# A change to a kernel

A Trainium2 kernel in raw Bass for eight cores. Each change is traced through the code before it is run; then its result is given, and at the end why.

## The inputs

From the reference program:

~~~python
kernel_name = 'mk_adj_preln_d2_adj_r2_20bb8a'
~~~

The reference program's inputs, by name, type and shape, before any split over the cores:

~~~text
x: float32 [8, 1024, 128]
adj: float32 [1024, 1024]
L0_gnn_Ws: float32 [3, 128, 128]
L0_gnn_bias: float32 [128]
L1_gnn_weight_1: float32 [128, 128, 7]
~~~

## The kernel

This version passes the check below. Parts that the changes do not touch are left out, as marked.

~~~python
from contextlib import ExitStack
import concourse.bass as bass
from concourse import mybir
F32 = mybir.dt.float32
F16 = mybir.dt.float16
BF16 = mybir.dt.bfloat16
I32 = mybir.dt.int32
ALU = mybir.AluOpType
ACT = mybir.ActivationFunctionType
AX = mybir.AxisListType
CORES = 8
P = 128
EXPONENT = 0x7F800000
ONE_ULP = 1 << 23
BIAS = 127
LEAST_DEGREE = 2.0 ** -45
PART_LOG = 14
PART = 2.0 ** PART_LOG
H_SCALE = 2.0 ** 11
ONES_SCALE = 2.0 ** 30
ROW_ROOT = 32.5
EPS = 1e-5
SCALE_FIELD = 189
BATCHES = ((0, 1), (2,), (3,), (4, 5), (6, 7), (8,))
def build(nc, x, adj_t, w0, bias, w1, out):
    _, M, F = x.shape
    N = M * P
    HALF = N // 2
    Q = M // 2
    EXACT = (5, 6, 7)
    with ExitStack() as ctx:
        def sb(name, shape, dt=F32):
            return ctx.enter_context(nc.sbuf_tensor(name, shape, dt))
        def sem(name):
            return ctx.enter_context(nc.semaphore(name))
        A32 = sb("A32", [P, M, M, P])
        ATh = sb("ATh", [P, M, M, P], F16)
        ATl = sb("ATl", [P, M, M, P], F16)
        AZh = sb("AZh", [P, M, P], F16)
        AZl = sb("AZl", [P, M, P], F16)
        AZ32 = sb("AZ32", [P, len(EXACT), P])
        x_in = sb("x_in", [P, M, F])
        xb = sb("xb", [P, M, F])
        xn = sb("xn", [P, M, F])
        x2 = sb("x2", [P, M, F])
        R0 = sb("R0", [P, M, F])
        G = sb("G", [P, M, F])
        HW = sb("HW", [P, M, 2, F])
        HV = sb("HV", [P, M, 4, F])
        XV = sb("XV", [P, M, F])
        R = sb("R", [P, M, F])
# ... lines 52 to 56 left out
        wcat = [sb("w0_in", [P, 3, F]), sb("w1_in", [P, 7, F])]
        NB = [3, 4]
        Wh = [sb(f"Wh{i}", [P, NB[i] * F], F16) for i in range(2)]
        Wl = [sb(f"Wl{i}", [P, NB[i] * F], F16) for i in range(2)]
        bias_b = sb("bias_b", [P, F])
        ident = sb("ident", [P, P])
        ident_bf = sb("ident_bf", [P, P], BF16)
        ones_bf = sb("ones_bf", [P, P], BF16)
        ones_16 = sb("ones_16", [P, 1], F16)
        ones_up = sb("ones_up", [P, 1])
        ones_rows_bf = sb("ones_rows_bf", [5, P], BF16)
        idle_src = sb("idle_src", [P, 4 * P], BF16)
        seed = sb("seed", [P, 1])
        first_root = sb("first_root", [P, 1])
        bn6 = sb("bn6", [P, M, 6])
        moments = sb("moments", [P, M, 2])
        var, sd, r0, nt, nt2, rstd, shift = (sb(n, [P, M]) for n in "var sd r0 nt nt2 rstd shift".split())
        gmax = sb("gmax", [P, M + 1])
        gmax_bf = gmax[:, :].bitcast(BF16).rearrange("p (m h) -> p m h", h=2)
        gpow, scale, back = (sb(n, [P, M + 1]) for n in "gpow scale back".split())
        deg_back = sb("deg_back", [P, M])
        root_in, root, positive, rinv0, rinv, d0, d1, d2, dp, dinv, drho, dr2 = (
            sb(n, [P, M]) for n in "root_in root positive rinv0 rinv d0 d1 d2 dp dinv drho dr2".split())
        zw0, zrow1, alpha0, alpha1, ev2, ev3, ev4 = (
            sb(n, [P, M]) for n in "zw0 zrow1 alpha0 alpha1 ev2 ev3 ev4".split())
        squares = sb("squares", [P, 5])
        squares_bf = squares[:, :].bitcast(BF16).rearrange("p (m h) -> p m h", h=2)
        fpow, frinv = sb("fpow", [P, 1]), sb("frinv", [P, 1])
        bcols, bcolp = sb("bcols", [P, 5]), sb("bcolp", [P, 5])
        bmax, bdiag, bound = sb("bmax", [5, 1]), sb("bdiag", [5, 5], BF16), sb("bound", [P, 5])
        wscale1, wback0, wback1, k0, c1k, dk = (
            sb(n, [P, 1]) for n in "wscale1 wback0 wback1 k0 c1k dk".split())
        c0, c0inv, c1, c1inv, c2, c2inv, c3, c3inv, c4, c4inv, grow, growp, growi, q2, q2p, q2i = (
            sb(n, [P, 1]) for n in
            "c0 c0inv c1 c1inv c2 c2inv c3 c3inv c4 c4inv grow growp growi q2 q2p q2i".split())
        def bank(name):
            return ctx.enter_context(nc.psum_tensor(name, [P, 512], F32))
        psY = [bank("psY0"), bank("psY1")]
        psT = [bank("psT0"), bank("psT1")]
        psW = [bank(f"psW{i}") for i in range(4)]
        Y_BANKS = (psY[0], psY[1], psT[1], psW[0], psW[1], psW[2], psW[3], psT[0])
        deg_ps = psY[0][:, 0:M]
        total_ps = psY[1][:, 0:M + 1]
        f_ps = psY[1][:, M + 1:M + 2]
        x_landed = [sem(f"x_landed{a}") for a in range(2)]
        adj_landed = [sem(f"adj_landed{k}") for k in range(M)]
        (w0_landed, w1_landed, bias_landed, out_landed, consts, ident_made, dve_step, w0_ready, w1_ready,
         gram, gram_max, total, scaled, at_hi, at_lo, zd_hi, zd_lo, zd_exact,
         ln_var, ln_sd, ln_shift, xn_act, xn_pool, xn_dve, xT_done, hT_hi, hT_lo,
         w_hi, w_lo, w1_scaled, g_done, hw_done, hw_copied, g_copied, degrees, root_in_ready, root_ready, f_col, f_sum, z_scale,
         b_squares, b_roots, b_cols, b_row_ps, b_row, b_bc_ps, b_bound_read,
         z_hi, z_lo, y_done, r_made, r0_done, xb_done, x2_done, hv_ps, hv_copied, xv_made,
         result_made) = (sem(n) for n in """w0_landed w1_landed bias_landed out_landed consts ident_made dve_step w0_ready
         w1_ready gram gram_max total scaled at_hi at_lo zd_hi zd_lo zd_exact
         ln_var ln_sd ln_shift xn_act xn_pool xn_dve xT_done hT_hi hT_lo
         w_hi w_lo w1_scaled g_done hw_done hw_copied g_copied degrees root_in_ready root_ready f_col f_sum z_scale
         b_squares b_roots b_cols b_row_ps b_row b_bc_ps b_bound_read
         z_hi z_lo y_done r_made r0_done xb_done x2_done hv_ps hv_copied xv_made result_made""".split())
        def half(a):
            return slice(a * HALF, (a + 1) * HALF)
        def node_tile(t):
            return slice(t * P, (t + 1) * P)
        def tiles(a):
            return range(a * Q, (a + 1) * Q)
        def in_bank(t):
            return slice((t % Q) * F, (t % Q + 1) * F)
        def g_tile(t):
            return psW[t // Q][:, in_bank(t)]
        def y_tile(p, t):
            if p == 2:
                return Y_BANKS[Q + t // 2][:, t % 2 * F:(t % 2 + 1) * F]
            return Y_BANKS[t][:, 0:F]
        def slot(r):
            return r + 1
        def batch_of(r):
            return [i for i, b in enumerate(BATCHES) if slot(r) in b][0]
        def y_count(p, t):
            return p * M + t + 1
        def z_ready(p, k):
            return p * M + k + 1
        def r_count(p, t):
            return {0: 0, 2: M, 3: 2 * M}[p] + t + 1
        def upper_half(ap):
            return ap.bitcast(BF16).rearrange("p (i h) -> p i h", h=2)[:, :, 1]
        block = ctx.enter_context(nc.Block())
        @block.sync
        def _(sp):
            sp.dma_start(x_in[:, 0:Q, :], x[:, 0:Q, :]).then_inc(x_landed[0], 16)
            sp.dma_start(wcat[0][:, :, :], w0).then_inc(w0_landed, 16)
            sp.dma_start(A32[:, 0, :, :].rearrange("p k i -> p (k i)"), adj_t[0]).then_inc(adj_landed[0], 16)
            sp.dma_start(x_in[:, Q:M, :], x[:, Q:M, :]).then_inc(x_landed[1], 16)
            for r in range(1, M):
                sp.dma_start(A32[:, r, :, :].rearrange("p k i -> p (k i)"), adj_t[r]).then_inc(adj_landed[r], 16)
            sp.dma_start(bias_b[:, :], bias.partition_broadcast(P)).then_inc(bias_landed, 16)
            sp.dma_start(wcat[1][:, :, :], w1).then_inc(w1_landed, 16)
# ... lines 152 to 156 left out
        def _(pool):
            nc.gpsimd.memset(ident[:, :], 0.0).then_inc(ident_made, 1)
            pool.wait_ge(ident_made, 1)
            nc.gpsimd.affine_select(out=ident[:, :], in_=ident[:, :], compare_op=ALU.not_equal, fill=1.0, base=0,
                                    pattern=[[-1, P]], channel_multiplier=1).then_inc(ident_made, 1)
            def zero_diagonal(out_ap, in_ap, done):
                nc.gpsimd.affine_select(out=out_ap, in_=in_ap, compare_op=ALU.not_equal, fill=0.0, base=0,
                                        pattern=[[-1, P]], channel_multiplier=1).then_inc(done, 1)
            def zero_hi(r):
                pool.wait_ge(at_hi, r + 1)
                zero_diagonal(AZh[:, r, :], ATh[:, r, r, :], zd_hi)
            def zero_lo(r):
                pool.wait_ge(at_lo, r + 1)
                zero_diagonal(AZl[:, r, :], ATl[:, r, r, :], zd_lo)
            def zero_exact(r):
                pool.wait_ge(adj_landed[r], 16)
                zero_diagonal(AZ32[:, EXACT.index(r), :], A32[:, r, r, :], zd_exact)
            pool.wait_ge(w0_landed, 16)
            nc.gpsimd.tensor_tensor(wcat[0][:, 1, :], wcat[0][:, 1, :], wcat[0][:, 0, :], ALU.subtract).then_inc(w0_ready, 1)
            pool.wait_ge(w0_ready, 1)
            nc.gpsimd.tensor_scalar(wcat[0][:, 0, :], wcat[0][:, 0, :], 2.0, 1.0, ALU.mult, ALU.mult).then_inc(w0_ready, 1)
            pool.wait_ge(ln_shift, 1)
            for t in (2, 3, 6, 7):
                nc.gpsimd.tensor_scalar(xn[:, t, :], x_in[:, t, :], rstd[:, t:t + 1], shift[:, t:t + 1],
                                        ALU.mult, ALU.add).then_inc(xn_pool, 1)
            zero_hi(0)
            zero_lo(0)
            zero_hi(1)
            zero_lo(1)
            zero_hi(2)
            zero_exact(5)
            zero_lo(2)
            zero_hi(3)
            zero_exact(6)
            zero_lo(3)
            zero_hi(4)
            zero_exact(7)
            zero_lo(4)
            pool.wait_ge(w1_landed, 16)
            nc.gpsimd.tensor_tensor(wcat[1][:, 0:3, :], wcat[1][:, 0:3, :], wcat[1][:, 4:7, :], ALU.add).then_inc(w1_ready, 1)
            for r in EXACT:
                zero_hi(r)
                zero_lo(r)
            pool.wait_ge(bias_landed, 16)
            for a in range(2):
                pool.wait_ge(x_landed[a], 16)
                nc.gpsimd.tensor_tensor(xb[:, a * Q:(a + 1) * Q, :], x_in[:, a * Q:(a + 1) * Q, :],
                                        bias_b[:, :].unsqueeze(1).broadcast_to([P, Q, F]), ALU.add).then_inc(xb_done, 1)
            for a in range(2):
                pool.wait_ge(hw_copied, 2 * (a + 1))
                pool.wait_ge(xb_done, a + 1)
                nc.gpsimd.tensor_tensor(R0[:, a * Q:(a + 1) * Q, :], xb[:, a * Q:(a + 1) * Q, :],
                                        HW[:, a * Q:(a + 1) * Q, 0, :], ALU.add).then_inc(r0_done, 1)
            for a in range(2):
                pool.wait_ge(ln_shift, 2 + a)
                t = tiles(a)[3]
                nc.gpsimd.tensor_scalar(xn[:, t, :], x2[:, t, :], rstd[:, t:t + 1], shift[:, t:t + 1],
                                        ALU.mult, ALU.add).then_inc(xn_pool, 1)
            for t in range(M):
                pool.wait_ge(x2_done, t + 1)
                pool.wait_ge(hv_copied, t + 1)
                nc.gpsimd.tensor_tensor(XV[:, t, :], x2[:, t, :], HV[:, t, 3, :], ALU.add).then_inc(xv_made, 1)
        @block.scalar
        def _(act):
            def deviation(call, s):
                act.wait_ge(ln_var, call + 1)
                nc.scalar.activation(sd[:, s], var[:, s], ACT.Sqrt).then_inc(ln_sd, 1)
            def normalise(call, src, ts):
                act.wait_ge(ln_shift, call + 1)
                for t in ts:
                    nc.scalar.activation(xn[:, t, :], src[:, t, :], ACT.Identity, scale=rstd[:, t:t + 1],
                                         bias=shift[:, t:t + 1]).then_inc(xn_act, 1)
            def adjacency_hi(r):
                act.wait_ge(adj_landed[r], 16)
                act.wait_ge(scaled, batch_of(r) + 1)
                nc.scalar.activation(ATh[:, r, :, :], A32[:, r, :, :], ACT.Copy,
                                     scale=scale[:, slot(r):slot(r) + 1]).then_inc(at_hi, 1)
            def transposed_hi(call, ps):
                act.wait_ge(xT_done, call + 1)
                nc.scalar.activation(hTh[:, half(call % 2)], ps[:, :], ACT.Relu).then_inc(hT_hi, 1)
            def weights_hi(layer, s):
                nc.scalar.activation(Wh[layer][:, :], wcat[layer][:, 0:NB[layer], :].rearrange("p k o -> p (k o)"),
                                     ACT.Copy, scale=s).then_inc(w_hi, 1)
            def split_hi(p, k, src, s):
                nc.scalar.activation(Zh[p % 2][:, k, :], src, ACT.Copy, scale=s).then_inc(z_hi, 1)
            def hw_to_sbuf(i):
                act.wait_ge(hw_done, i + 1)
                ps = psW[2 + i % 2][:, :].rearrange("p (t w f) -> p t w f", t=2, w=2)
                nc.scalar.activation(HW[:, 2 * i:2 * i + 2, :, :], ps, ACT.Copy, scale=wback0[:, :]).then_inc(hw_copied, 1)
            def hv_to_sbuf(t):
                act.wait_ge(hv_ps, t + 1)
                nc.scalar.activation(HV[:, t, :, :].rearrange("p v f -> p (v f)"), psY[t % 2][:, :], ACT.Copy,
                                     scale=wback1[:, :]).then_inc(hv_copied, 1)
            act.wait_ge(consts, 6)
            nc.scalar.activation(first_root[:, :], seed[:, :], ACT.Sqrt)
            act.wait_ge(ident_made, 2)
            nc.scalar.activation(ident_bf[:, :], ident[:, :], ACT.Copy).then_inc(ident_made, 1)
            adjacency_hi(0)
            deviation(0, slice(0, M))
            act.wait_ge(w0_ready, 2)
            weights_hi(0, scale[:, 0:1])
            normalise(0, x_in, (0, 1, 4, 5))
            adjacency_hi(1)
            transposed_hi(0, psW[2])
            adjacency_hi(2)
            transposed_hi(1, psW[3])
            for r in range(3, M - 1):
                adjacency_hi(r)
            act.wait_ge(root_in_ready, 1)
            nc.scalar.activation(root[:, :], root_in[:, :], ACT.Sqrt).then_inc(root_ready, 1)
            for a in range(2):
                act.wait_ge(g_done, (a + 1) * Q)
                nc.scalar.activation(G[:, a * Q:(a + 1) * Q, :].rearrange("p t f -> p (t f)"), psW[a][:, :], ACT.Copy,
                                     scale=wback0[:, :]).then_inc(g_copied, 1)
            act.wait_ge(z_scale, 1)
            for k in range(M):
                act.wait_ge(g_copied, k // Q + 1)
                split_hi(0, k, G[:, k, :], zw0[:, k:k + 1])
            adjacency_hi(M - 1)
            for i in range(Q):
                hw_to_sbuf(i)
            act.wait_ge(b_squares, 1)
            nc.scalar.activation(bcols[:, :], squares[:, :], ACT.Sqrt).then_inc(b_roots, 1)
            act.wait_ge(z_scale, 2)
            for t in range(M):
                act.wait_ge(r_made, r_count(0, t))
                split_hi(1, t, R[:, t, :], zrow1[:, t:t + 1])
            act.wait_ge(w1_scaled, 1)
            act.wait_ge(w1_ready, 1)
            weights_hi(1, wscale1[:, :])
            deviation(1, slice(0, Q))
            normalise(1, x2, tiles(0)[:1])
            transposed_hi(2, psT[1])
            act.wait_ge(z_scale, 3)
            hv_to_sbuf(0)
            deviation(2, slice(Q, M))
            act.wait_ge(hv_copied, 1)
            split_hi(2, 0, HV[:, 0, 0, :], c2[:, :])
            hv_to_sbuf(1)
            normalise(2, x2, tiles(1)[:1])
            act.wait_ge(hv_copied, 2)
            split_hi(2, 1, HV[:, 1, 0, :], c2[:, :])
            for t in range(2, M):
                hv_to_sbuf(t)
                if t == 2:
                    transposed_hi(3, psW[0])
                act.wait_ge(hv_copied, t + 1)
                split_hi(2, t, HV[:, t, 0, :], c2[:, :])
            for p, s in ((3, c3), (4, c4)):
                for t in range(M):
                    act.wait_ge(r_made, r_count(p - 1, t))
                    split_hi(p, t, R[:, t, :], s[:, :])
        @block.tensor
        def _(pe):
            def norm_transposes(call, ps):
                for t in tiles(call % 2):
                    last = nc.tensor.transpose(ps[:, in_bank(t)], xn[:, t, :], ident[:, :])
                last.then_inc(xT_done, 1)
            def gram_of(blocks, ps):
                for i, b in enumerate(blocks):
                    last = nc.tensor.matmul(ps, upper_half(b), upper_half(b), start=(i == 0), stop=(i == len(blocks) - 1))
                return last
            def gram_bank(s):
                b = [i for i, batch in enumerate(BATCHES) if s in batch][0]
                i = BATCHES[b].index(s)
                return psT[b % 2][:, i * P:(i + 1) * P]
            def adjacency_gram(r):
                pe.wait_ge(adj_landed[r], 16)
                gram_of([A32[:, r, k, :] for k in range(M)], gram_bank(slot(r))).then_inc(gram, 1)
            def batch_total(b):
                pe.wait_ge(gram_max, b + 1)
                s = slice(BATCHES[b][0], BATCHES[b][-1] + 1)
                nc.tensor.matmul(total_ps[:, s], ones_bf[:, :], gmax_bf[:, s, 1], start=True, stop=True).then_inc(total, 1)
            def weight_products(out_ps, h_tile, w, layer):
                h, l = hTh[:, node_tile(h_tile)], hTl[:, node_tile(h_tile)]
                nc.tensor.matmul(out_ps, h, Wh[layer][:, w], start=True, stop=False)
                nc.tensor.matmul(out_ps, h, Wl[layer][:, w], start=False, stop=False)
                return nc.tensor.matmul(out_ps, l, Wh[layer][:, w], start=False, stop=True)
            def split_degrees(r):
                pe.wait_ge(at_hi, r + 1)
                pe.wait_ge(at_lo, r + 1)
                others = [k for k in range(M) if k != r]
                for part in (ATh, ATl):
                    for k in others:
                        nc.tensor.matmul(deg_ps[:, r:r + 1], part[:, r, k, :], ones_16[:, :],
                                         start=(part is ATh and k == others[0]), stop=False)
                pe.wait_ge(zd_hi, r + 1)
                nc.tensor.matmul(deg_ps[:, r:r + 1], AZh[:, r, :], ones_16[:, :], start=False, stop=False)
                pe.wait_ge(zd_lo, r + 1)
                nc.tensor.matmul(deg_ps[:, r:r + 1], AZl[:, r, :], ones_16[:, :], start=False, stop=True).then_inc(degrees, 1)
            def exact_degrees(r):
                pe.wait_ge(adj_landed[r], 16)
                others = [k for k in range(M) if k != r]
                for k in others:
                    nc.tensor.matmul(deg_ps[:, r:r + 1], A32[:, r, k, :], ones_up[:, :], start=(k == others[0]), stop=False)
                pe.wait_ge(zd_exact, EXACT.index(r) + 1)
                nc.tensor.matmul(deg_ps[:, r:r + 1], AZ32[:, EXACT.index(r), :], ones_up[:, :], start=False,
                                 stop=True).then_inc(degrees, 1)
            def keep_clock_up(ps, n):
                for _ in range(n):
                    nc.tensor.matmul(ps[:, :], ident_bf[:, :], idle_src[:, :], start=True, stop=True)
            def first_products(t):
                weight_products(g_tile(t), t, slice(0, F), 0).then_inc(g_done, 1)
            def second_products(i):
                for t in (2 * i, 2 * i + 1):
                    last = weight_products(psW[2 + i % 2][:, t % 2 * 2 * F:(t % 2 + 1) * 2 * F], t, slice(F, 3 * F), 0)
                last.then_inc(hw_done, 1)
            def adjacency(p, t, k):
                if p < 2 and k == t:
                    return AZh[:, t, :], AZl[:, t, :]
                return ATh[:, t, k, :], ATl[:, t, k, :]
            def bank_free(p, t):
                if p == 0:
                    if t in (3, 4):
                        pe.wait_ge(g_copied, 2)
                    elif t in (5, 6):
                        pe.wait_ge(hw_copied, Q)
                    elif t == 7:
                        pe.wait_ge(b_bound_read, 1)
# ... lines 376 to 388 left out
            def product(p, t, ks):
                z, zl = Zh[p % 2], Zl[p % 2]
                if ks[0] == 0:
                    bank_free(p, t)
                if p == 0 and ks[0] == 0:
                    pe.wait_ge(at_hi, t + 1)
                    pe.wait_ge(at_lo, t + 1)
                    pe.wait_ge(zd_hi, t + 1)
                    pe.wait_ge(zd_lo, t + 1)
                for k in ks:
                    first = k == 0 and (p != 2 or t % 2 == 0)
                    h, l = adjacency(p, t, k)
                    pe.wait_ge(z_hi, z_ready(p, k))
                    nc.tensor.matmul(y_tile(p, t), h, z[:, k, :], start=first, stop=False)
                    nc.tensor.matmul(y_tile(p, t), l, z[:, k, :], start=False, stop=False)
                    pe.wait_ge(z_lo, z_ready(p, k))
                    last = nc.tensor.matmul(y_tile(p, t), h, zl[:, k, :], start=False,
                                            stop=(k == M - 1 and (p != 2 or t % 2 == 1)))
                    if k == M - 1:
                        last.then_inc(y_done, 1)
            def hv_products(t):
                if t >= 2:
                    pe.wait_ge(hv_copied, t - 1)
                pe.wait_ge(w_lo, 2)
                pe.wait_ge(hT_lo, 3 + t // Q)
                weight_products(psY[t % 2][:, :], t, slice(0, 4 * F), 1).then_inc(hv_ps, 1)
            def column_of_product(k):
                for t in range(M):
                    product(2, t, [k])
            pe.wait_ge(ident_made, 3)
            pe.wait_ge(consts, 6)
            pe.wait_ge(w0_ready, 2)
            gram_of([wcat[0][:, i, :] for i in range(NB[0])], gram_bank(0)).then_inc(gram, 1)
            adjacency_gram(0)
            batch_total(0)
            adjacency_gram(1)
            batch_total(1)
            pe.wait_ge(xn_act, 2)
            pe.wait_ge(xn_pool, 2)
            norm_transposes(0, psW[2])
            pe.wait_ge(xn_act, 4)
            pe.wait_ge(xn_pool, 4)
            norm_transposes(1, psW[3])
            adjacency_gram(2)
            batch_total(2)
            adjacency_gram(3)
            split_degrees(0)
            adjacency_gram(4)
            batch_total(3)
            adjacency_gram(5)
            split_degrees(1)
            exact_degrees(5)
            adjacency_gram(6)
            batch_total(4)
            split_degrees(2)
            exact_degrees(6)
            adjacency_gram(7)
            split_degrees(3)
            batch_total(5)
            exact_degrees(7)
            split_degrees(4)
            pe.wait_ge(w_lo, 1)
            pe.wait_ge(hT_lo, 1)
            for t in tiles(0):
                first_products(t)
            pe.wait_ge(hT_lo, 2)
            for t in tiles(1):
                first_products(t)
            pe.wait_ge(f_col, 1)
            nc.tensor.matmul(f_ps, ones_bf[:, :], squares_bf[:, 1:2, 1], start=True, stop=True).then_inc(f_sum, 1)
            second_products(0)
            second_products(1)
            keep_clock_up(psT[1], 2)
            for k in range(M):
                for t in (0, 1):
                    product(0, t, [k])
            pe.wait_ge(w1_ready, 1)
            gram_of([wcat[1][:, i, :] for i in range(NB[1])], psT[0][:, 0:P]).then_inc(gram, 1)
            product(0, 2, range(M))
            product(0, 3, range(M))
            pe.wait_ge(hw_copied, 1)
            second_products(2)
            pe.wait_ge(hw_copied, 2)
            second_products(3)
            product(0, 4, range(M))
            product(0, 5, range(M))
            pe.wait_ge(b_cols, 1)
            nc.tensor.matmul(psT[0][0:5, 0:P], upper_half(bcolp[:, :]), ident_bf[:, :], start=True,
                             stop=True).then_inc(b_row_ps, 1)
            product(0, 6, range(Q))
            pe.wait_ge(b_row, 1)
            nc.tensor.matmul(psT[0][:, 0:5], ones_rows_bf[:, :], bdiag[:, :], start=True, stop=True).then_inc(b_bc_ps, 1)
            product(0, 6, range(Q, M))
            product(0, 7, range(M))
# ... lines 483 to 521 left out
        def _(dve):
            steps = [0]
            def step(instruction):
                instruction.then_inc(dve_step, 1)
                steps[0] += 1
                return steps[0]
            def tile_statistics(t, src, made=0):
                if made:
                    dve.wait_ge(x2_done, made)
                return step(nc.vector.bn_stats(bn6[:, t, :], src[:, t, :]))
            def norm_variance(ts, statistics):
                for t, n in zip(ts, statistics):
                    dve.wait_ge(dve_step, n)
                    last = nc.vector.bn_aggr(moments[:, t, :], bn6[:, t, :])
                dve.wait_ge(dve_step, step(last))
                s = slice(ts[0], ts[-1] + 1)
                nc.vector.tensor_scalar(var[:, s], moments[:, s, 1], EPS, None, ALU.add).then_inc(ln_var, 1)
            def norm_factors(call, s):
                dve.wait_ge(ln_sd, call + 1)
                n = step(nc.vector.reciprocal(r0[:, s], sd[:, s]))
                dve.wait_ge(dve_step, n)
                n = step(nc.vector.tensor_tensor(nt[:, s], r0[:, s], var[:, s], ALU.mult))
                dve.wait_ge(dve_step, n)
                n = step(nc.vector.scalar_tensor_tensor(nt2[:, s], nt[:, s], -0.5 * H_SCALE, r0[:, s], ALU.mult, ALU.mult))
                dve.wait_ge(dve_step, n)
                n = step(nc.vector.scalar_tensor_tensor(rstd[:, s], nt2[:, s], 1.5 * H_SCALE, r0[:, s], ALU.add, ALU.mult))
                dve.wait_ge(dve_step, n)
                nc.vector.scalar_tensor_tensor(shift[:, s], moments[:, s, 0], -1.0, rstd[:, s], ALU.mult,
                                               ALU.mult).then_inc(ln_shift, 1)
            def normalise(src, ts):
                for t in ts:
                    last = nc.vector.tensor_scalar(xn[:, t, :], src[:, t, :], moments[:, t, 0:1], rstd[:, t:t + 1],
                                                   ALU.subtract, ALU.mult)
                last.then_inc(xn_dve, 1)
            def transposed_lo(call, ps):
                h = half(call % 2)
                dve.wait_ge(hT_hi, call + 1)
                nc.vector.scalar_tensor_tensor(hTl[:, h], ps[:, :], 0.0, hTh[:, h], ALU.max, ALU.subtract).then_inc(hT_lo, 1)
            def power_of_two(out_ap, in_ap):
                return step(nc.vector.tensor_scalar(out_ap.bitcast(I32), in_ap.bitcast(I32), EXPONENT, None, ALU.bitwise_and))
            def half_exponent(out_ap, in_ap):
                return step(nc.vector.tensor_scalar(out_ap.bitcast(I32), in_ap.bitcast(I32), 1, EXPONENT,
                                                    ALU.logical_shift_right, ALU.bitwise_and))
            def inverse_power(out_ap, pow_ap, log):
                return nc.vector.tensor_scalar(out_ap.bitcast(I32), pow_ap.bitcast(I32), -1.0,
                                               float((2 * BIAS + log) * ONE_ULP), ALU.mult, ALU.add)
            def inverse_root(out_ap, half_ap, log):
                return nc.vector.tensor_scalar(out_ap.bitcast(I32), half_ap.bitcast(I32), -1.0,
                                               float((SCALE_FIELD + log) * ONE_ULP), ALU.mult, ALU.add)
            def batch_maximum(b):
                dve.wait_ge(gram, BATCHES[b][-1] + 1)
                n = len(BATCHES[b])
                s = slice(BATCHES[b][0], BATCHES[b][-1] + 1)
                nc.vector.tensor_reduce(gmax[:, s], psT[b % 2][:, 0:n * P].rearrange("p (m i) -> p m i", m=n), AX.X,
                                        ALU.max).then_inc(gram_max, 1)
            def batch_scale(b):
                dve.wait_ge(total, b + 1)
                s = slice(BATCHES[b][0], BATCHES[b][-1] + 1)
                n = half_exponent(gpow[:, s], total_ps[:, s])
                dve.wait_ge(dve_step, n)
                inverse_root(scale[:, s], gpow[:, s], PART_LOG).then_inc(scaled, 1)
                return n
            def adjacency_lo(r):
                dve.wait_ge(at_hi, r + 1)
                nc.vector.scalar_tensor_tensor(ATl[:, r, :, :], A32[:, r, :, :], scale[:, slot(r):slot(r) + 1],
                                               ATh[:, r, :, :], ALU.mult, ALU.subtract).then_inc(at_lo, 1)
            def weights_lo(layer, s):
                dve.wait_ge(w_hi, layer + 1)
                nc.vector.scalar_tensor_tensor(Wl[layer][:, :], wcat[layer][:, 0:NB[layer], :].rearrange("p k o -> p (k o)"),
                                               s, Wh[layer][:, :], ALU.mult, ALU.subtract).then_inc(w_lo, 1)
            def split_lo(p, k, src, s):
                nc.vector.scalar_tensor_tensor(Zl[p % 2][:, k, :], src, s, Zh[p % 2][:, k, :], ALU.mult,
                                               ALU.subtract).then_inc(z_lo, 1)
            nc.vector.memset(seed[:, :], 1.0).then_inc(consts, 1)
            nc.vector.memset(ones_bf[:, :], 1.0).then_inc(consts, 1)
            nc.vector.memset(ones_16[:, :], 1.0).then_inc(consts, 1)
            nc.vector.memset(ones_up[:, :], ONES_SCALE).then_inc(consts, 1)
            nc.vector.memset(ones_rows_bf[:, :], 1.0).then_inc(consts, 1)
            nc.vector.memset(idle_src[:, :], 0.0).then_inc(consts, 1)
            step(nc.vector.memset(deg_back[:, EXACT[0]:M], 1.0 / ONES_SCALE))
            dve.wait_ge(x_landed[0], 16)
            statistics = [tile_statistics(t, x_in) for t in tiles(0)]
            batch_maximum(0)
            dve.wait_ge(x_landed[1], 16)
            statistics += [tile_statistics(t, x_in) for t in tiles(1)[:2]]
            batch_scale(0)
            statistics += [tile_statistics(t, x_in) for t in tiles(1)[2:]]
            norm_variance(range(M), statistics)
            batch_maximum(1)
            norm_factors(0, slice(0, M))
            batch_scale(1)
            adjacency_lo(0)
            batch_maximum(2)
            dve.wait_ge(scaled, 1)
            weights_lo(0, scale[:, 0:1])
            batch_scale(2)
# ... lines 618 to 620 left out
            batch_scale(3)
            adjacency_lo(2)
            transposed_lo(1, psW[3])
            batch_maximum(4)
            adjacency_lo(3)
            batch_scale(4)
            batch_maximum(5)
            adjacency_lo(4)
            n_last_power = batch_scale(5)
            dve.wait_ge(dve_step, n_last_power)
            to_back = float((2 * BIAS - SCALE_FIELD - PART_LOG) * ONE_ULP)
            n_back = step(nc.vector.tensor_scalar(back[:, :].bitcast(I32), gpow[:, :].bitcast(I32), to_back, None, ALU.add))
            nc.vector.tensor_scalar(k0[:, :], scale[:, 0:1], 1 / 4, 2.0 ** 40, ALU.mult, ALU.min)
            dve.wait_ge(dve_step, n_back)
            n = step(nc.vector.tensor_scalar(deg_back[:, 0:EXACT[0]], back[:, 1:1 + EXACT[0]], 1.0, None, ALU.mult))
            n_wback = step(nc.vector.tensor_scalar(wback0[:, :], back[:, 0:1], 1 / H_SCALE, None, ALU.mult))
            dve.wait_ge(degrees, M)
            dve.wait_ge(dve_step, n_wback)
            nc.vector.scalar_tensor_tensor(root_in[:, :], deg_ps, LEAST_DEGREE, deg_back[:, :], ALU.max,
                                           ALU.mult).then_inc(root_in_ready, 1)
            n_pos = step(nc.vector.tensor_scalar(positive[:, :], deg_ps, 0.0, None, ALU.is_gt))
            dve.wait_ge(root_in_ready, 1)
            n = step(nc.vector.reciprocal(rinv0[:, :], root_in[:, :]))
            dve.wait_ge(dve_step, n)
            n_rinv = step(nc.vector.tensor_tensor(rinv[:, :], rinv0[:, :], positive[:, :], ALU.mult))
            dve.wait_ge(dve_step, n_rinv)
            nc.vector.tensor_reduce(squares[:, 1:2], rinv[:, :], AX.X, ALU.max).then_inc(f_col, 1)
            dve.wait_ge(root_ready, 1)
            n = step(nc.vector.reciprocal(d0[:, :], root[:, :]))
            dve.wait_ge(dve_step, n)
            n = step(nc.vector.tensor_tensor(d1[:, :], d0[:, :], root_in[:, :], ALU.mult))
            n_dp = step(nc.vector.tensor_tensor(dp[:, :], d0[:, :], positive[:, :], ALU.mult))
            dve.wait_ge(dve_step, n)
            n = step(nc.vector.scalar_tensor_tensor(d2[:, :], d1[:, :], -0.5, d0[:, :], ALU.mult, ALU.mult))
            dve.wait_ge(f_sum, 1)
            n_f = half_exponent(fpow[:, :], f_ps)
            dve.wait_ge(dve_step, n)
# ... lines 658 to 660 left out
            dve.wait_ge(dve_step, n)
            nc.vector.tensor_scalar(zw0[:, :], dinv[:, :], frinv[:, :], k0[:, :], ALU.mult, ALU.mult).then_inc(z_scale, 1)
            n_c0 = step(nc.vector.tensor_scalar(c0[:, :], frinv[:, :], k0[:, :], None, ALU.mult))
            n_2 = step(nc.vector.tensor_tensor(drho[:, :], rinv[:, :], gmax[:, 1:M + 1], ALU.mult))
            nc.vector.tensor_reduce(squares[:, 0:1], gmax[:, 1:M + 1], AX.X, ALU.max)
            nc.vector.tensor_scalar(squares[:, 4:5], gmax[:, 0:1], 1.0, None, ALU.mult)
            dve.wait_ge(dve_step, n_c0)
            n_c0 = step(inverse_power(c0inv[:, :], c0[:, :], 0))
            dve.wait_ge(dve_step, n_2)
            n_2 = step(nc.vector.tensor_tensor(dr2[:, :], drho[:, :], rinv[:, :], ALU.mult))
            dve.wait_ge(dve_step, n_2)
            n_sq = step(nc.vector.tensor_reduce(squares[:, 2:3], dr2[:, :], AX.X, ALU.max))
            dve.wait_ge(dve_step, n_c0)
            n_alpha = step(nc.vector.scalar_tensor_tensor(alpha0[:, :], dinv[:, :], c0inv[:, :], back[:, 1:M + 1],
                                                          ALU.mult, ALU.mult))
            for k in range(M):
                dve.wait_ge(z_hi, z_ready(0, k))
                split_lo(0, k, G[:, k, :], zw0[:, k:k + 1])
            for r in EXACT:
                adjacency_lo(r)
            dve.wait_ge(gram, M + 2)
            dve.wait_ge(dve_step, n_sq)
            nc.vector.tensor_reduce(squares[:, 3:4], psT[0][:, 0:P], AX.X, ALU.max).then_inc(b_squares, 1)
            dve.wait_ge(dve_step, n_alpha)
            def first_sum(t):
                dve.wait_ge(y_done, t + 1)
                dve.wait_ge(hw_copied, t // 2 + 1)
                nc.vector.scalar_tensor_tensor(R[:, t, :], y_tile(0, t), alpha0[:, t:t + 1], HW[:, t, 1, :],
                                               ALU.mult, ALU.subtract).then_inc(r_made, 1)
            def first_lo(t):
                dve.wait_ge(r_made, r_count(0, t))
                dve.wait_ge(z_hi, z_ready(1, t))
                split_lo(1, t, R[:, t, :], zrow1[:, t:t + 1])
# ... lines 694 to 700 left out
            dve.wait_ge(dve_step, n)
            nc.vector.tensor_scalar(bdiag[:, :], ident_bf[0:5, 0:5], bmax[:, :], None, ALU.mult).then_inc(b_row, 1)
            first_sum(2)
            dve.wait_ge(b_bc_ps, 1)
            nc.vector.tensor_scalar(bound[:, :], psT[0][:, 0:5], 2.0, 2.0 ** -50, ALU.mult, ALU.max).then_inc(b_bound_read, 1)
            dve.wait_ge(b_bound_read, 1)
            n = step(nc.vector.tensor_scalar(grow[:, :], bound[:, 2:3], ROW_ROOT, 1.0, ALU.mult, ALU.add))
# ... lines 708 to 718 left out
            dve.wait_ge(dve_step, n)
            nc.vector.tensor_scalar(zrow1[:, :], dinv[:, :], c1[:, :], None, ALU.mult).then_inc(z_scale, 1)
            n_c1 = step(inverse_power(c1inv[:, :], c1[:, :], 0))
            for t in range(3, 6):
# ... lines 723 to 732 left out
            dve.wait_ge(dve_step, n_w)
            nc.vector.tensor_scalar(q2[:, :], bound[:, 0:1], ROW_ROOT, 1.0, ALU.mult, ALU.add).then_inc(w1_scaled, 1)
            n = step(nc.vector.tensor_scalar(c2inv[:, :], bound[:, 3:4], 4 / PART, None, ALU.mult))
            dve.wait_ge(w1_scaled, 1)
            n_q = power_of_two(q2p[:, :], q2[:, :])
            dve.wait_ge(dve_step, n_c1)
# ... lines 739 to 752 left out
            dve.wait_ge(dve_step, n)
            nc.vector.tensor_scalar(c4[:, :], c3[:, :], q2i[:, :], None, ALU.mult).then_inc(z_scale, 1)
            dve.wait_ge(dve_step, n_4)
            n_ev = step(nc.vector.tensor_scalar(ev4[:, :], back[:, 1:M + 1], c4inv[:, :], None, ALU.mult))
            weights_lo(1, wscale1[:, :])
            def second_state(t):
                dve.wait_ge(y_done, y_count(1, t))
                nc.vector.scalar_tensor_tensor(x2[:, t, :], y_tile(1, t), alpha1[:, t:t + 1], R0[:, t, :],
                                               ALU.mult, ALU.add).then_inc(x2_done, 1)
                return tile_statistics(t, x2, t + 1)
            def hv_lo(t):
                dve.wait_ge(hv_copied, t + 1)
                dve.wait_ge(z_hi, z_ready(2, t))
                split_lo(2, t, HV[:, t, 0, :], c2[:, :])
# ... lines 767 to 776 left out
            normalise(x2, tiles(1)[1:3])
            dve.wait_ge(z_scale, 3)
            hv_lo(0)
            hv_lo(1)
# ... lines 781 to 799 left out
_INS = ["x", "adj", "L0_gnn_Ws", "L0_gnn_bias", "L1_gnn_weight_1"]
def kernel(**inputs):
# ... lines 802 to 807 left out
    B, N, F = a["x"].shape
    M = N // P
# ... lines 810 to 815 left out
    for name in _INS:
        shape = a[name].shape[1:] if name == "x" else a[name].shape
        args.append(nc.dram_tensor(f"in_{name}_dram", shape, _mybir.dt.from_np(a[name].dtype), kind="ExternalInput").ap())
    args.append(nc.dram_tensor("out_0_dram", (M, P, F), _mybir.dt.float32, kind="ExternalOutput").ap())
# ... lines 820 to 824 left out
~~~

## The check

Each version is built for the chip and then run in the instruction-level simulator with its race detector on. The run must end, and the outputs must be finite and agree with the reference within bounds. A version can fail by a data race, a semaphore race, a deadlock, NaN or inf, wrong values, a read of memory that it has not written, or a refusal by the build. The simulator fills memory that was never written with NaN and refuses most reads of bytes that still belong to an earlier tile.

## Change 1, to the kernel above

~~~diff
--- before.py
+++ after.py
@@ -17,7 +17,6 @@
 PART_LOG = 14
 PART = 2.0 ** PART_LOG
 H_SCALE = 2.0 ** 11
-ONES_SCALE = 2.0 ** 30
 ROW_ROOT = 32.5
 EPS = 1e-5
 SCALE_FIELD = 189
@@ -27,7 +26,6 @@
     N = M * P
     HALF = N // 2
     Q = M // 2
-    EXACT = (5, 6, 7)
     with ExitStack() as ctx:
         def sb(name, shape, dt=F32):
             return ctx.enter_context(nc.sbuf_tensor(name, shape, dt))
@@ -38,7 +36,6 @@
         ATl = sb("ATl", [P, M, M, P], F16)
         AZh = sb("AZh", [P, M, P], F16)
         AZl = sb("AZl", [P, M, P], F16)
-        AZ32 = sb("AZ32", [P, len(EXACT), P])
         x_in = sb("x_in", [P, M, F])
         xb = sb("xb", [P, M, F])
         xn = sb("xn", [P, M, F])
@@ -63,7 +60,6 @@
         ident_bf = sb("ident_bf", [P, P], BF16)
         ones_bf = sb("ones_bf", [P, P], BF16)
         ones_16 = sb("ones_16", [P, 1], F16)
-        ones_up = sb("ones_up", [P, 1])
         ones_rows_bf = sb("ones_rows_bf", [5, P], BF16)
         idle_src = sb("idle_src", [P, 4 * P], BF16)
         seed = sb("seed", [P, 1])
@@ -74,7 +70,6 @@
         gmax = sb("gmax", [P, M + 1])
         gmax_bf = gmax[:, :].bitcast(BF16).rearrange("p (m h) -> p m h", h=2)
         gpow, scale, back = (sb(n, [P, M + 1]) for n in "gpow scale back".split())
-        deg_back = sb("deg_back", [P, M])
         root_in, root, positive, rinv0, rinv, d0, d1, d2, dp, dinv, drho, dr2 = (
             sb(n, [P, M]) for n in "root_in root positive rinv0 rinv d0 d1 d2 dp dinv drho dr2".split())
         zw0, zrow1, alpha0, alpha1, ev2, ev3, ev4 = (
@@ -101,13 +96,13 @@
         x_landed = [sem(f"x_landed{a}") for a in range(2)]
         adj_landed = [sem(f"adj_landed{k}") for k in range(M)]
         (w0_landed, w1_landed, bias_landed, out_landed, consts, ident_made, dve_step, w0_ready, w1_ready,
-         gram, gram_max, total, scaled, at_hi, at_lo, zd_hi, zd_lo, zd_exact,
+         gram, gram_max, total, scaled, at_hi, at_lo, zd_hi, zd_lo,
          ln_var, ln_sd, ln_shift, xn_act, xn_pool, xn_dve, xT_done, hT_hi, hT_lo,
          w_hi, w_lo, w1_scaled, g_done, hw_done, hw_copied, g_copied, degrees, root_in_ready, root_ready, f_col, f_sum, z_scale,
          b_squares, b_roots, b_cols, b_row_ps, b_row, b_bc_ps, b_bound_read,
          z_hi, z_lo, y_done, r_made, r0_done, xb_done, x2_done, hv_ps, hv_copied, xv_made,
          result_made) = (sem(n) for n in """w0_landed w1_landed bias_landed out_landed consts ident_made dve_step w0_ready
-         w1_ready gram gram_max total scaled at_hi at_lo zd_hi zd_lo zd_exact
+         w1_ready gram gram_max total scaled at_hi at_lo zd_hi zd_lo
          ln_var ln_sd ln_shift xn_act xn_pool xn_dve xT_done hT_hi hT_lo
          w_hi w_lo w1_scaled g_done hw_done hw_copied g_copied degrees root_in_ready root_ready f_col f_sum z_scale
          b_squares b_roots b_cols b_row_ps b_row b_bc_ps b_bound_read
@@ -168,9 +163,6 @@
             def zero_lo(r):
                 pool.wait_ge(at_lo, r + 1)
                 zero_diagonal(AZl[:, r, :], ATl[:, r, r, :], zd_lo)
-            def zero_exact(r):
-                pool.wait_ge(adj_landed[r], 16)
-                zero_diagonal(AZ32[:, EXACT.index(r), :], A32[:, r, r, :], zd_exact)
             pool.wait_ge(w0_landed, 16)
             nc.gpsimd.tensor_tensor(wcat[0][:, 1, :], wcat[0][:, 1, :], wcat[0][:, 0, :], ALU.subtract).then_inc(w0_ready, 1)
             pool.wait_ge(w0_ready, 1)
@@ -184,17 +176,14 @@
             zero_hi(1)
             zero_lo(1)
             zero_hi(2)
-            zero_exact(5)
             zero_lo(2)
             zero_hi(3)
-            zero_exact(6)
             zero_lo(3)
             zero_hi(4)
-            zero_exact(7)
             zero_lo(4)
             pool.wait_ge(w1_landed, 16)
             nc.gpsimd.tensor_tensor(wcat[1][:, 0:3, :], wcat[1][:, 0:3, :], wcat[1][:, 4:7, :], ALU.add).then_inc(w1_ready, 1)
-            for r in EXACT:
+            for r in range(5, M):
                 zero_hi(r)
                 zero_lo(r)
             pool.wait_ge(bias_landed, 16)
@@ -247,7 +236,7 @@
                 act.wait_ge(hv_ps, t + 1)
                 nc.scalar.activation(HV[:, t, :, :].rearrange("p v f -> p (v f)"), psY[t % 2][:, :], ACT.Copy,
                                      scale=wback1[:, :]).then_inc(hv_copied, 1)
-            act.wait_ge(consts, 6)
+            act.wait_ge(consts, 5)
             nc.scalar.activation(first_root[:, :], seed[:, :], ACT.Sqrt)
             act.wait_ge(ident_made, 2)
             nc.scalar.activation(ident_bf[:, :], ident[:, :], ACT.Copy).then_inc(ident_made, 1)
@@ -260,19 +249,18 @@
             transposed_hi(0, psW[2])
             adjacency_hi(2)
             transposed_hi(1, psW[3])
-            for r in range(3, M - 1):
+            for r in range(3, M):
                 adjacency_hi(r)
-            act.wait_ge(root_in_ready, 1)
-            nc.scalar.activation(root[:, :], root_in[:, :], ACT.Sqrt).then_inc(root_ready, 1)
             for a in range(2):
                 act.wait_ge(g_done, (a + 1) * Q)
                 nc.scalar.activation(G[:, a * Q:(a + 1) * Q, :].rearrange("p t f -> p (t f)"), psW[a][:, :], ACT.Copy,
                                      scale=wback0[:, :]).then_inc(g_copied, 1)
+            act.wait_ge(root_in_ready, 1)
+            nc.scalar.activation(root[:, :], root_in[:, :], ACT.Sqrt).then_inc(root_ready, 1)
             act.wait_ge(z_scale, 1)
             for k in range(M):
                 act.wait_ge(g_copied, k // Q + 1)
                 split_hi(0, k, G[:, k, :], zw0[:, k:k + 1])
-            adjacency_hi(M - 1)
             for i in range(Q):
                 hw_to_sbuf(i)
             act.wait_ge(b_squares, 1)
@@ -344,14 +332,6 @@
                 nc.tensor.matmul(deg_ps[:, r:r + 1], AZh[:, r, :], ones_16[:, :], start=False, stop=False)
                 pe.wait_ge(zd_lo, r + 1)
                 nc.tensor.matmul(deg_ps[:, r:r + 1], AZl[:, r, :], ones_16[:, :], start=False, stop=True).then_inc(degrees, 1)
-            def exact_degrees(r):
-                pe.wait_ge(adj_landed[r], 16)
-                others = [k for k in range(M) if k != r]
-                for k in others:
-                    nc.tensor.matmul(deg_ps[:, r:r + 1], A32[:, r, k, :], ones_up[:, :], start=(k == others[0]), stop=False)
-                pe.wait_ge(zd_exact, EXACT.index(r) + 1)
-                nc.tensor.matmul(deg_ps[:, r:r + 1], AZ32[:, EXACT.index(r), :], ones_up[:, :], start=False,
-                                 stop=True).then_inc(degrees, 1)
             def keep_clock_up(ps, n):
                 for _ in range(n):
                     nc.tensor.matmul(ps[:, :], ident_bf[:, :], idle_src[:, :], start=True, stop=True)
@@ -416,7 +396,7 @@
                 for t in range(M):
                     product(2, t, [k])
             pe.wait_ge(ident_made, 3)
-            pe.wait_ge(consts, 6)
+            pe.wait_ge(consts, 5)
             pe.wait_ge(w0_ready, 2)
             gram_of([wcat[0][:, i, :] for i in range(NB[0])], gram_bank(0)).then_inc(gram, 1)
             adjacency_gram(0)
@@ -437,15 +417,12 @@
             batch_total(3)
             adjacency_gram(5)
             split_degrees(1)
-            exact_degrees(5)
             adjacency_gram(6)
             batch_total(4)
             split_degrees(2)
-            exact_degrees(6)
             adjacency_gram(7)
             split_degrees(3)
             batch_total(5)
-            exact_degrees(7)
             split_degrees(4)
             pe.wait_ge(w_lo, 1)
             pe.wait_ge(hT_lo, 1)
@@ -454,10 +431,12 @@
             pe.wait_ge(hT_lo, 2)
             for t in tiles(1):
                 first_products(t)
+            second_products(0)
+            second_products(1)
+            for r in range(5, M):
+                split_degrees(r)
             pe.wait_ge(f_col, 1)
             nc.tensor.matmul(f_ps, ones_bf[:, :], squares_bf[:, 1:2, 1], start=True, stop=True).then_inc(f_sum, 1)
-            second_products(0)
-            second_products(1)
             keep_clock_up(psT[1], 2)
             for k in range(M):
                 for t in (0, 1):
@@ -595,10 +574,8 @@
             nc.vector.memset(seed[:, :], 1.0).then_inc(consts, 1)
             nc.vector.memset(ones_bf[:, :], 1.0).then_inc(consts, 1)
             nc.vector.memset(ones_16[:, :], 1.0).then_inc(consts, 1)
-            nc.vector.memset(ones_up[:, :], ONES_SCALE).then_inc(consts, 1)
             nc.vector.memset(ones_rows_bf[:, :], 1.0).then_inc(consts, 1)
             nc.vector.memset(idle_src[:, :], 0.0).then_inc(consts, 1)
-            step(nc.vector.memset(deg_back[:, EXACT[0]:M], 1.0 / ONES_SCALE))
             dve.wait_ge(x_landed[0], 16)
             statistics = [tile_statistics(t, x_in) for t in tiles(0)]
             batch_maximum(0)
@@ -632,11 +609,12 @@
             n_back = step(nc.vector.tensor_scalar(back[:, :].bitcast(I32), gpow[:, :].bitcast(I32), to_back, None, ALU.add))
             nc.vector.tensor_scalar(k0[:, :], scale[:, 0:1], 1 / 4, 2.0 ** 40, ALU.mult, ALU.min)
             dve.wait_ge(dve_step, n_back)
-            n = step(nc.vector.tensor_scalar(deg_back[:, 0:EXACT[0]], back[:, 1:1 + EXACT[0]], 1.0, None, ALU.mult))
             n_wback = step(nc.vector.tensor_scalar(wback0[:, :], back[:, 0:1], 1 / H_SCALE, None, ALU.mult))
+            for r in range(5, M):
+                adjacency_lo(r)
             dve.wait_ge(degrees, M)
             dve.wait_ge(dve_step, n_wback)
-            nc.vector.scalar_tensor_tensor(root_in[:, :], deg_ps, LEAST_DEGREE, deg_back[:, :], ALU.max,
+            nc.vector.scalar_tensor_tensor(root_in[:, :], deg_ps, LEAST_DEGREE, back[:, 1:M + 1], ALU.max,
                                            ALU.mult).then_inc(root_in_ready, 1)
             n_pos = step(nc.vector.tensor_scalar(positive[:, :], deg_ps, 0.0, None, ALU.is_gt))
             dve.wait_ge(root_in_ready, 1)
@@ -676,8 +654,6 @@
             for k in range(M):
                 dve.wait_ge(z_hi, z_ready(0, k))
                 split_lo(0, k, G[:, k, :], zw0[:, k:k + 1])
-            for r in EXACT:
-                adjacency_lo(r)
             dve.wait_ge(gram, M + 2)
             dve.wait_ge(dve_step, n_sq)
             nc.vector.tensor_reduce(squares[:, 3:4], psT[0][:, 0:P], AX.X, ALU.max).then_inc(b_squares, 1)
~~~

### Trace

1. Hunks in order.
 - Constants: `ONES_SCALE`, `EXACT` go. Buffers `AZ32`, `ones_up`, `deg_back` go. Semaphore `zd_exact` goes from both lists.
 - Pool: `zero_exact` and its three calls go; the last loop becomes `for r in range(5, M)`.
 - ACT: `consts` 6 to 5; `adjacency_hi(7)` moves up into `range(3, M)`; the G copies from psW[0], psW[1] move ahead of `act.wait_ge(root_in_ready, 1)` and the `root` Sqrt.
 - PE: `exact_degrees` goes; `consts` 5; `second_products(0)`, `(1)` (psW[2], psW[3]) move ahead of the `f_col` wait; `split_degrees(5..7)` (psY[0]) added after them.
 - DVE: two memsets go; the `deg_back` copy goes; `adjacency_lo(5..7)` moves before `dve.wait_ge(degrees, M)`; `root_in` reads `back[:, 1:M + 1]`.

2. Counts. Constants left: seed, ones_bf, ones_16, ones_rows_bf, idle_src, each incrementing `consts` once, so 5 is reachable and means all five. The semaphore tuple drops one name on each side, so the unpacking still matches. `degrees` gets 5 increments from `split_degrees(0..4)` and 3 from `split_degrees(5..7)`, total 8 = M. `gram` is untouched: 9 before w1, M + 2 = 10 after it.

3. Do the removed names survive somewhere? `EXACT` was used in the `AZ32` buffer, `zero_exact`, `exact_degrees`, the memset, the copy and two loops, all changed. No printed use is left. Space only shrinks.

4. Does the earlier conversion deadlock? ACT `adjacency_hi(5)`: slot 6, batch 4, waits `scaled` 5. `adjacency_hi(7)`: slot 8, batch 5, waits `scaled` 6. DVE `batch_scale(5)` waits `total` 6, from PE `batch_total(5)`, which waits `gram_max` 6, from `batch_maximum(5)`, which waits `gram` 9 from `adjacency_gram(7)`. On DVE only `adjacency_lo(4)` stands between, waiting `at_hi` 5; ACT `adjacency_hi(4)` needs slot 5, batch 3, `scaled` 4, already issued. On PE, `split_degrees(3)` before `batch_total(5)` needs `at_lo` 4 and `zd_lo` 4, both earlier on their queues. No cycle here.

5. Next, the tail of the degree chain. PE issues first products (waiting `w_lo` 1, `hT_lo` 1 and 2), then second products, then `split_degrees(5)`: `at_hi` 6, `at_lo` 6, `zd_hi` 6, `zd_lo` 6. DVE `adjacency_lo(5)` waits `at_hi` 6, from ACT before the G copies. Pool reaches `zero_hi(5)` after `w1_landed`, a load from SP that waits on nothing printed before it. Middle trip r=6 needs 7 of each, last r=7 needs 8. Then `degrees` 8 releases DVE, `root_in_ready` releases ACT, `f_col` releases PE. ACT's G copies now wait `g_done` 4 and 8, issued by PE before `split_degrees(5)`. No cycle. `at_hi` and `at_lo` remain in row order 0..7, presuming the row-1 call is among the left-out DVE lines, as `at_lo` would otherwise be short.

6. Banks of the moved second products: `second_products(0)` writes psW[2], `(1)` writes psW[3]. Earlier contents were the transposes, read by ACT `transposed_hi` and then DVE `transposed_lo`. The PE wait `pe.wait_ge(hT_lo, 2)` follows both reads, since `transposed_lo` waits `hT_hi`. Bank reuse is ordered.

7. Bank psY[0]: `split_degrees(5)` starts column 5 with start=True. The Trainium skill's PSUM page says the flag clears bits, not data, over the bank; columns 0..4 are finished groups, so their data stays. Groups follow one another on PE, so none is open at once. DVE reads `deg_ps` only after `degrees` 8. Closed.

8. `root_in` reads `back[:, 1:M + 1]`. It was written by the step `n_back`, and `dve.wait_ge(dve_step, n_back)` stands before. Degrees of rows 5..7 now carry the per-row scale in ATh, ATl, and `back` undoes it per row, as for rows 0..4. Values agree. `adjacency_lo` reads `scale` behind `at_hi`, which follows `scaled`.

9. Operands of the moved G copy: it reads psW[a] (`g_done`), and `scale=wback0[:, :]`. Who orders wback0? Its writer is DVE: `n_wback = step(nc.vector.tensor_scalar(wback0[:, :], back[:, 0:1], ...))`, which increments only `dve_step`. In the old order ACT had first waited `root_in_ready` 1, and the `root_in` instruction was issued after `dve.wait_ge(dve_step, n_wback)`; that carried wback0 to ACT. Now the copies precede that wait.

10. Can another path carry it? ACT's last waits before the copy are `adj_landed[7]`, `scaled` 6 and `g_done` 4. `scaled` 6 is incremented by `batch_scale(5)`, which stands before `n_back`, hence before wback0. `g_done` comes from PE first products, which wait `w_lo` 1, `hT_lo` 2, and earlier `at_lo` 5, `zd_lo` 5, `total` chain: DVE increments all made before `batch_scale(5)` ended. The DVE increments later than wback0 are `at_lo` 6..8, but those are waited by PE in `split_degrees(5)`, after `first_products`, and by Pool; neither reaches `g_done`. So no chain exists for a=0, and for a=1 `g_done` 8 adds only more first products.

11. Is it benign in time? The wback0 write comes a few short DVE steps after `scaled` 6, while ACT first runs `adjacency_hi(7)` over 1024 elements, so the value is likely there. The engines synchronize only through semaphores, per the Trainium skill's overview, so likely timing is not an order. A write on DVE and a read on ACT of the same SBUF bytes are left unordered.

12. Later `hw_to_sbuf` also reads wback0, but behind `act.wait_ge(z_scale, 1)`, whose producer follows `root_in`; ordered. The product waits on `g_copied` are unaffected by the copies moving earlier. `keep_clock_up(psT[1], 2)` overwrites batch 5's gram, whose reader finished before `gram_max` 6, waited in `batch_total(5)`. Closed.

13. Weighing: no deadlock, count error, or wrong value follows. The unordered wback0 access is present on every schedule as a missing edge, and a race detector would be expected to report it at the first G copy. The forecast is a data race on wback0. The left-out lines do not lie between the deciding ACT and DVE lines.

Verdict before the run: it fails with a data race (chance of passing: 5 in 100).

### Result

The version failed with a data race.

~~~text
RaceCondition: Single-core race (core 0)
READ(wback0) without proper synchronization with prior op WRITE(wback0) which is DVE instruction #56, but this READ is only synchronized with DVE instructions through #53.
Prior Instruction I-2505 : DVE TensorScalarPtr wait:S[dve_step]>=20 out=[dt.float32@wback0_set:[[1, 128], [1, 1]]] in=[dt.float32@back_set:[[9, 128], [1, 1]], 0.00048828125] op0=AluOpType.mult reverse0=False op1=AluOpType.bypass reverse1=False apply_transpose=False is_tensor_scalar_addr=False is_scalar_tensor_tensor=False is_tensor_tensor_scan=False negate_second_output=False  update:S[dve_step]++1
Current Instruction I-215 : ACT Activation wait:S[g_done]>=4 out=[dt.float32@G_set:[[1024, 128], [1, 512]]] in=[dt.float32@psW0_set:[[512, 128], [1, 512]], 0, dt.float32@wback0_set:[[1, 128], [1, 1]], 0] func=ActivationFunctionType.Copy  update:S[g_copied]++1
~~~

## Trying a fix

Steps 9 and 10 found this fault: ACT I-215, waiting `g_done` 4, knows DVE only through #53, while I-2505 writes `wback0` as #56. A repair must supply that edge before both `G` copies; a dedicated semaphore keeps the new ACT order and needs no hard-coded `dve_step` count.

~~~diff
--- before.py
+++ after.py
@@ -96,4 +96,5 @@
         x_landed = [sem(f"x_landed{a}") for a in range(2)]
         adj_landed = [sem(f"adj_landed{k}") for k in range(M)]
+        wback0_ready = sem("wback0_ready")
         (w0_landed, w1_landed, bias_landed, out_landed, consts, ident_made, dve_step, w0_ready, w1_ready,
          gram, gram_max, total, scaled, at_hi, at_lo, zd_hi, zd_lo,
@@ -252,4 +253,5 @@
             for r in range(3, M):
                 adjacency_hi(r)
+            act.wait_ge(wback0_ready, 1)
             for a in range(2):
                 act.wait_ge(g_done, (a + 1) * Q)
@@ -610,9 +612,9 @@
             nc.vector.tensor_scalar(k0[:, :], scale[:, 0:1], 1 / 4, 2.0 ** 40, ALU.mult, ALU.min)
             dve.wait_ge(dve_step, n_back)
-            n_wback = step(nc.vector.tensor_scalar(wback0[:, :], back[:, 0:1], 1 / H_SCALE, None, ALU.mult))
+            nc.vector.tensor_scalar(wback0[:, :], back[:, 0:1], 1 / H_SCALE, None, ALU.mult).then_inc(wback0_ready, 1)
             for r in range(5, M):
                 adjacency_lo(r)
             dve.wait_ge(degrees, M)
-            dve.wait_ge(dve_step, n_wback)
+            dve.wait_ge(wback0_ready, 1)
             nc.vector.scalar_tensor_tensor(root_in[:, :], deg_ps, LEAST_DEGREE, back[:, 1:M + 1], ALU.max,
                                            ALU.mult).then_inc(root_in_ready, 1)
~~~

The writer of `wback0` now increments `wback0_ready`, and ACT waits for it before either `G` copy. DVE reaches the writer before `adjacency_lo(5)` and the `degrees` wait, so no cycle forms. Later `dve_step` numbers are computed by `step`, so they shift together. One semaphore replaces the removed `zd_exact`. A left-out use of `n_wback` or a second race hidden by the first remains possible, but the other moved operands have waits. Chance of passing: 88 in 100.

The patched version passed the check.

The run confirms that the patched version passes with this edge; it was not run on a chip. The patch cures the fault and keeps the change's new ACT order. It gives up only starting a `G` copy before its scale is written, an overlap that was never safe. A wait for the right `dve_step` count at the same ACT line would also serve. The replaced DVE wait before `root_in` was not tested alone.

## Why change 1 failed

The rule is in the Trainium skill's architecture overview: engines run in parallel and synchronize only through semaphores. Before the change, `act.wait_ge(root_in_ready, 1)` protected the copies although it does not name `wback0`, because `root_in` was issued after `dve.wait_ge(dve_step, n_wback)`. A chip could therefore scale G by stale bytes in the failing version. The 1024-element `adjacency_hi(7)` makes the right order probable, without guaranteeing it.

The trace in hindsight. Steps 9 and 10 decided the case, and their conclusion holds.

Step 10 also lists `zd_lo` 5 and `total` among DVE increments, though Pool raises the first and PE the second; the DVE work behind both is still before `n_back`. It puts `hT_lo` 2 behind the first copy's `g_done` 4 and says that `g_done` 8 adds only more first products. In the code `g_done` 4 rests on `hT_lo` 1, and the wait for `hT_lo` 2 comes between the two sets of products; its DVE work is also before `n_back`. Another false detail is "The DVE increments later than wback0 are `at_lo` 6..8". Many others follow, such as `root_in_ready`, `f_col` and `z_scale`; none reaches `g_done` 4 or 8, so the conclusion stands.

Step 5 presumed the row-1 `adjacency_lo` among the left-out lines. The patched version, with those lines unchanged, passed, which supports the absence of a deadlock and the counts of steps 2 to 8. No second fault showed.

To carry over. When a read is moved ahead of a wait on its queue, list every operand of it, scalar `scale=` pointers included, and check which remaining wait carries each operand's writer; the moved-past wait may have ordered a buffer it does not name.
